# A change to a kernel

A Trainium2 kernel in Tile for eight cores. Each change is traced through the code before it is run; then its result is given, and at the end why.

## The inputs

From the reference program:

~~~python
kernel_name = 'mk_xattn_seq_d1_seqx_r4_e59146'
~~~

The reference program's inputs, by name, type and shape, before any split over the cores:

~~~text
x: bfloat16 [8, 512, 256]
ctx_1024: bfloat16 [8, 1601, 256]
L0_xattn_Wq: bfloat16 [256, 256]
L0_xattn_bq: bfloat16 [256]
L0_xattn_Wk: bfloat16 [256, 256]
L0_xattn_bk: bfloat16 [256]
L0_xattn_Wv: bfloat16 [256, 256]
L0_xattn_bv: bfloat16 [256]
L0_xattn_Wo: bfloat16 [256, 256]
L0_xattn_bo: bfloat16 [256]
L0_xattn_ln_g: bfloat16 [256]
L0_xattn_ln_b: bfloat16 [256]
~~~

## The kernel

This version passes the check below.

~~~python
from concourse import mybir
from concourse.libnrt import PhysicalAddress, logical_to_physical_core_id
from concourse.masks import make_identity
from concourse.kernels.custom_comms.operand import get_peer_info
BF = mybir.dt.bfloat16
F32 = mybir.dt.float32
U32 = mybir.dt.uint32
ALU = mybir.AluOpType
ACTF = mybir.ActivationFunctionType
ET = mybir.EngineType
N = 512
D = 256
S = 1601
KT = 13
TAIL = S - 12 * 128
SAFE = 64.0
SPLITS = [(0, 2), (2, 1), (3, 1)]
def input_shard_spec():
    b = ("core_a", "core_b", "hbm")
    return {"x": (b, None, None), "ctx_1024": (b, None, None)}
def kernel(tc, ins, outs):
    nc = tc.nc
    out = outs[0]
    x, ctx = ins["x"], ins["ctx_1024"]
    W = {k: ins["L0_xattn_" + k] for k in ("Wq", "bq", "Wk", "bk", "Wv", "bv", "Wo", "bo", "ln_g", "ln_b")}
    with (
        tc.sbuf_pool(name="const", bufs=1) as cp,
        tc.sbuf_pool(name="ptile", bufs=32) as pp,
        tc.sbuf_pool(name="work", bufs=3) as wp,
        tc.psum_pool(name="ps", bufs=3) as sps,
        tc.psum_pool(name="pa", bufs=1) as aps,
        tc.psum_pool(name="pm", bufs=1) as mps,
    ):
        every = cp.tile([128, 8, 4, D], BF, name="every")
        with tc.collective(replica_groups=[list(range(8))], shared_outs=[every[:]], sems=len(SPLITS)) as cc:
            body(tc, nc, cc, out, x, ctx, W, every, cp, pp, wp, sps, aps, mps)
def body(tc, nc, cc, out, x, ctx, W, every, cp, pp, wp, sps, aps, mps):
    x_sb = cp.tile([128, 4, D], BF, name="x_sb")
    c_sb = cp.tile([128, KT, D], BF, name="c_sb")
    wq_sb = cp.tile([128, 2, D], BF, name="wq_sb")
    wk_sb = cp.tile([128, 2, D], BF, name="wk_sb")
    wv_sb = cp.tile([128, 2, D], BF, name="wv_sb")
    brow = cp.tile([1, 2, 16, 32], BF, name="brow")
    bv_b = cp.tile([128, D], BF, name="bv_b")
    g_b = cp.tile([128, D], BF, name="g_b")
    b_b = cp.tile([128, D], BF, name="b_b")
    wo_p = cp.tile([128, 4, D], BF, name="wo_p")
    xs = x[0].rearrange("(p t) d -> p t d", t=4)
    cmain = ctx[0][0:1536, :].rearrange("(p t) d -> p t d", t=12)
    zb = cp.tile([128, 512], BF, name="zb")
    setup = tc.manual_schedule(engines={ET.Pool, ET.DVE})
    setup.__enter__()
    nc.vector.memset(brow[:, 0].rearrange("p h d -> p (h d)").bitcast(U32), 0)
    nc.vector.memset(brow[:, 1].rearrange("p h d -> p (h d)").bitcast(U32), 0x3F803F80)
    nc.vector.memset(zb[:, 0:256].bitcast(U32), 0)
    nc.gpsimd.dma_start(out=brow[:, 0, :, 0:16], in_=W["bq"][:].rearrange("(o h d) -> o h d", o=1, d=16))
    nc.gpsimd.dma_start(out=brow[:, 1, :, 0:16], in_=W["bk"][:].rearrange("(o h d) -> o h d", o=1, d=16))
    nc.sync.dma_start(out=x_sb[:, 0:2], in_=xs[:, 0:2])
    nc.scalar.dma_start(out=wq_sb[:], in_=W["Wq"][:, :].rearrange("(k p) n -> p k n", p=128))
    nc.sync.dma_start(out=c_sb[:, 0:2], in_=cmain[:, 0:2])
    nc.scalar.dma_start(out=wk_sb[:], in_=W["Wk"][:, :].rearrange("(k p) n -> p k n", p=128))
    nc.sync.dma_start(out=c_sb[:, 2:4], in_=cmain[:, 2:4])
    nc.sync.dma_start(out=c_sb[:, 4:8], in_=cmain[:, 4:8])
    nc.sync.dma_start(out=c_sb[:, 8:12], in_=cmain[:, 8:12])
    nc.sync.dma_start(out=c_sb[0:TAIL, 12], in_=ctx[0][1536:S, :])
    nc.sync.dma_start(out=x_sb[:, 2:4], in_=xs[:, 2:4])
    nc.sync.dma_start(out=wv_sb[:], in_=W["Wv"][:, :].rearrange("(k p) n -> p k n", p=128))
    nc.sync.dma_start(out=bv_b[:], in_=W["bv"][:].partition_broadcast(128))
    ident = cp.tile([128, 128], BF, name="ident")
    make_identity(nc, ident[:])
    wqp = cp.tile([128, 2, 16, 32], BF, name="wqp")
    wkp = cp.tile([128, 2, 16, 32], BF, name="wkp")
    warm = cp.tile([128, 8], F32, name="warm")
    nc.vector.memset(warm[:], 0.0)
    nc.scalar.activation(warm[:], warm[:], ACTF.Exp)
    nc.vector.memset(wqp[:].rearrange("p k h d -> p (k h d)").bitcast(U32), 0)
    nc.vector.memset(wkp[:].rearrange("p k h d -> p (k h d)").bitcast(U32), 0)
    v_t = [cp.tile([128, 2, 16, 32], BF, name=f"v_p{i}") for i in range(7)]
    nc.vector.memset(zb[:, 256:512].bitcast(U32), 0)
    for t in range(7):
        nc.gpsimd.memset(v_t[t][:, 0:2 if t < 6 else 1, :, 16:32], 1.0)
    nc.gpsimd.memset(wo_p[:], 0.0)
    bo_sel = cp.tile([128, 4], BF, name="bo_sel")
    nc.gpsimd.memset(bo_sel[:], 0.0)
    for j in range(4):
        nc.vector.tensor_reduce(bo_sel[:, j:j + 1], ident[:, 32 * j:32 * j + 32], axis=mybir.AxisListType.X, op=ALU.max)
    kx = [cp.tile([128, 16], BF, name=f"kx{g}") for g in range(4)]
    vx = cp.tile([16, 16, 32], BF, name="vx")
    px = [cp.tile([16, N], BF, name=f"px{i}") for i in range(2)]
    for g in range(4):
        nc.gpsimd.memset(kx[g][:], 0.0)
    ones_c = cp.tile([128, 1], BF, name="ones_c")
    nc.gpsimd.memset(ones_c[:], 1.0)
    mhalf = cp.tile([128, 4], F32, name="mhalf")
    nc.gpsimd.memset(mhalf[:], -0.5)
    wsrc = W["Wo"][:, :].rearrange("(g j d) n -> j d g n", j=4, d=16)
    for j in range(4):
        nc.sync.dma_start(out=wo_p[32 * j:32 * j + 16], in_=wsrc[j])
    nc.sync.dma_start(out=wo_p[16:17, 0, :], in_=W["bo"][:].unsqueeze(0))
    nc.sync.dma_start(out=g_b[:], in_=W["ln_g"][:].partition_broadcast(128))
    nc.sync.dma_start(out=b_b[:], in_=W["ln_b"][:].partition_broadcast(128))
    setup.__exit__(None, None, None)
    def wpad(dst, src, h0, h1):
        nc.vector.tensor_copy(dst[:, :, h0:h1, 0:16], src[:].rearrange("p k (h d) -> p k h d", d=16)[:, :, h0:h1])
    xT = [cp.tile([128, 2, 2, 128], BF, name=f"xT{i}") for i in range(2)]
    QT, KTt, cT = {}, {}, {}
    bias_f = cp.tile([128, 2, 4], F32, name="bias_f")
    def bank(shape, dt=F32, early=False):
        if early == "acc":
            flat = acc_t[:].rearrange("p a b -> p (a b)")
            if dt == BF:
                flat = flat.bitcast(BF)
            n = 1
            for d in shape[1:]:
                n *= d
            flat = flat[:, 0:n]
            if len(shape) == 2:
                return flat
            if len(shape) == 3:
                return flat.rearrange("p (a b) -> p a b", a=shape[1])
            return flat.rearrange("p (a b c) -> p a b c", a=shape[1], b=shape[2])
        if early:
            return sps.tile(shape, dt, name="s", tag="s", padded_shape=None)
        return mps.tile(shape, dt, name="m", tag="m")
    def bias_cols():
        ps = bank([128, 2, 4])
        for i in range(2):
            for g in range(4):
                nc.tensor.matmul(ps[:, i, g:g + 1], lhsT=brow[0:1, i, 4 * g:4 * g + 4, :], rhs=ident[0:1, 0:1], start=True, stop=True)
        nc.vector.tensor_copy(bias_f[:], ps[:])
    def x_transpose(t0, nt, early=False):
        ps = bank([128, 2, nt, 128], BF, early)
        for k in range(2):
            for t in range(nt):
                nc.tensor.transpose(ps[:, k, t, :], x_sb[:, t0 + t, 128 * k:128 * k + 128], ident[:])
        nc.vector.tensor_copy(xT[t0 // 2][:], ps[:])
    def q_proj(g, t0, nt, early=False, mid=None):
        ps = bank([128, nt * 128], F32, early)
        for c in range(nt // 2):
            for k in range(2):
                nc.tensor.matmul(ps[:, 256 * c:256 * c + 256], lhsT=wqp[:, k, 4 * g:4 * g + 4, :], rhs=xT[t0 // 2 + c][:, k],
                                 start=(k == 0), stop=(k == 1))
        if mid:
            mid()
        dst = cp.tile([128, nt * 128], BF, name=f"QT{g}_{t0}")
        for t in range(nt):
            QT[g, t0 + t] = (dst, t)
        nc.vector.tensor_scalar(dst[:], ps[:], bias_f[:, 0, g:g + 1], 0.25, op0=ALU.add, op1=ALU.mult)
    def c_transpose(t0, nt, early=False, eng="dve"):
        ps = bank([128, 2, nt, 128], BF, early)
        for k in range(2):
            for t in range(nt):
                rows = TAIL if t0 + t == 12 else 128
                nc.tensor.transpose(ps[:, k, t, 0:rows], c_sb[0:rows, t0 + t, 128 * k:128 * k + 128], ident[0:rows, 0:rows])
        if t0 == 12:
            dst = cp.tile([128, 2, 129], BF, name="cT12")
            cT[12] = (dst, 0)
            for k in range(2):
                nc.vector.tensor_copy(dst[:, k, 0:128].rearrange("p (a b) -> p a b", a=2), ps[:, k, :, 0:64].to_broadcast([128, 2, 64]))
            nc.vector.tensor_copy(dst[:, :, 128:129], ps[:, :, 0, 64:65])
            return
        w = 128
        dst = cp.tile([128, 2, nt, w], BF, name=f"cT{t0}")
        for t in range(nt):
            cT[t0 + t] = (dst, t)
        nc.vector.tensor_copy(dst[:], ps[:, :, :, 0:w])
    def k_proj(g, t0, nt, early=False, eng="dve"):
        cols = (nt - 1) * 128 + (TAIL if t0 + nt == KT else 128)
        ps = bank([128, cols], F32, early)
        t = 0
        while t < nt:
            src, o = cT[t0 + t]
            m = 1
            while t + m < nt and cT[t0 + t + m][0] is src:
                m += 1
            c0, c1 = t * 128, min(cols, (t + m) * 128)
            for k in range(2):
                rhs = src[:, k, 64:129] if t0 + t == 12 else src[:, k, o:o + m]
                nc.tensor.matmul(ps[:, c0:c1], lhsT=wkp[:, k, 4 * g:4 * g + 4, :], rhs=rhs, start=(k == 0), stop=(k == 1))
            t += m
        kt = cp.tile([128, cols], BF, name=f"KT{g}_{t0}")
        for t in range(nt):
            KTt[g, t0 + t] = (kt, t)
        dst = kt[:]
        hp = tc.high_priority()
        hp.__enter__()
        if eng == "act":
            nc.scalar.activation(dst, ps[:], ACTF.Identity, bias=bias_f[:, 1, g:g + 1])
        else:
            nc.vector.tensor_scalar(dst, ps[:], bias_f[:, 1, g:g + 1], None, op0=ALU.add)
        hp.__exit__(None, None, None)
        if t0 == 12:
            nc.vector.tensor_tensor(kx[g][:, 4 * g:4 * g + 4], bo_sel[:], kt[:, 64:65].to_broadcast([128, 4]), op=ALU.mult)
    def v_proj(t0, nt, early=False):
        ps = bank([128, nt, D], F32, early)
        for t in range(nt):
            src, o = cT[t0 + t]
            for k in range(2):
                nc.tensor.matmul(ps[:, t], lhsT=src[:, k, 0:128] if t0 == 12 else src[:, k, o], rhs=wv_sb[:, k], start=(k == 0), stop=(k == 1))
        for t in range(nt):
            nc.vector.tensor_tensor(v_t[t0 // 2][:, t, :, 0:16], ps[:, t].rearrange("p (h d) -> p h d", d=16),
                                    bv_b[:].rearrange("p (h d) -> p h d", d=16), op=ALU.add)
    def v_last():
        ps = bank([128, D])
        for k in range(2):
            nc.tensor.matmul(ps[0:16], lhsT=cT[12][0][:, k, 128:129].to_broadcast([128, 16]), rhs=wv_sb[:, k], start=(k == 0), stop=(k == 1))
        row = wp.tile([16, D], F32, name="vrow", tag="vrow")
        nc.vector.tensor_tensor(row[:], ps[0:16], bv_b[0:16], op=ALU.add)
        mask = ident[0:16, 0:16].unsqueeze(2).to_broadcast([16, 16, 16])
        nc.vector.tensor_tensor(vx[:, :, 0:16], row[:].rearrange("p (h d) -> p h d", d=16), mask, op=ALU.mult)
        nc.vector.tensor_copy(vx[:, :, 16:32], mask)
    def x_scores(lot):
        ps = sps.tile([128, 2, 512], F32, name="s", tag="s")
        for t in (0, 2):
            for i in range(2):
                qt, o = QT[2 * lot + i, t]
                nc.tensor.matmul(ps[0:16, 0, 128 * t:128 * t + 256], lhsT=kx[2 * lot + i][:], rhs=qt[:, 128 * o:128 * o + 256],
                                 start=(i == 0), stop=(i == 1))
        nc.scalar.activation(px[lot][:], ps[0:16, 0], ACTF.Exp)
    def dummy(n, k=1):
        ps = mps.tile([128, 512], F32, name="m", tag="m")
        for _ in range(k):
            nc.tensor.matmul(ps[0:32, 0:n], lhsT=zb[:, 0:32], rhs=zb[:, 0:n], start=True, stop=True)
    def warm_pe(n, k):
        for _ in range(k):
            nc.tensor.matmul(acc_t[0:32].rearrange("p a b -> p (a b)")[:, 0:n], lhsT=zb[:, 0:32], rhs=zb[:, 0:n], start=True, stop=True)
    acc_t = aps.tile([128, 2, 256], F32, name="acc")
    sched = tc.manual_schedule(engines={ET.PE, ET.Activation, ET.DVE})
    sched.__enter__()
    warm_pe(256, 10)
    wpad(wqp, wq_sb, 0, 4)
    wpad(wkp, wk_sb, 0, 4)
    x_transpose(0, 2, early=True)
    warm_pe(256, 1)
    c_transpose(0, 2, early=True)
    q_proj(0, 0, 2, early=True, mid=bias_cols)
    k_proj(0, 0, 2, early=True, eng="act")
    warm_pe(256, 1)
    c_transpose(2, 2)
    warm_pe(256, 1)
    def rest_pads():
        wpad(wqp, wq_sb, 4, 16)
        wpad(wkp, wk_sb, 4, 16)
    done = {("q", 0), ("k", 0, 0), ("k", 0, 1), ("k", 0, 2), ("k", 0, 3)}
    def T(f, *a):
        return (f, a)
    def run_task(t):
        f, a = t
        f(*a)
        if f is q_proj and a[1] == 0:
            done.add(("q", a[0]))
        if f is k_proj:
            k_square(*a[0:2])
            for i in range(a[2]):
                done.add(("k", a[0], a[1] + i))
        if f is v_proj:
            for i in range(a[1]):
                done.add(("v", a[0] + i))
        if f is v_last:
            done.add("vx")
        if f is x_scores:
            done.add(("x", a[0]))
    A = "acc"
    plan = {
        0: [T(k_proj, 0, 2, 2), T(c_transpose, 4, 4, A)],
        1: [T(k_proj, 0, 4, 4), T(c_transpose, 8, 4, A)],
        2: [T(k_proj, 0, 8, 4), T(c_transpose, 12, 1, A)],
        3: [T(rest_pads), T(k_proj, 0, 12, 1), T(x_transpose, 2, 2, A), T(v_proj, 0, 2)],
        4: [T(q_proj, 1, 0, 4, A), T(v_proj, 2, 2)],
        5: [T(k_proj, 1, 0, 4, A), T(v_proj, 4, 2)], 6: [T(k_proj, 1, 4, 4, A), T(v_proj, 6, 2)], 7: [T(v_proj, 8, 2, A), T(k_proj, 1, 12, 1)],
        8: [T(v_proj, 10, 2)], 9: [T(k_proj, 1, 8, 4)], 10: [T(v_proj, 12, 1), T(q_proj, 0, 2, 2)],
        11: [T(q_proj, 2, 0, 4), T(v_last)], 12: [T(k_proj, 2, 0, 4), T(x_scores, 0)], 13: [T(k_proj, 2, 12, 1)],
        14: [T(k_proj, 2, 4, 4)], 16: [T(k_proj, 2, 8, 4)], 17: [T(q_proj, 3, 0, 4)], 18: [T(k_proj, 3, 12, 1)], 19: [T(k_proj, 3, 0, 4)],
        20: [T(x_scores, 1)], 21: [T(k_proj, 3, 4, 4)], 23: [T(k_proj, 3, 8, 4)],
    }
    attnT = {(g, t0): cp.tile([128, nt * 128], BF, name=f"at{g}_{t0}") for t0, nt in SPLITS for g in range(4)}
    def p_tile(nk, w):
        return pp.tile([128, 2, nk, w], BF, name=f"p{nk}", tag="p")
    def score(g, q0, w, kt0, nk, hp, p=None):
        ps = sps.tile([128, 2, 512], F32, name="s", tag="s")
        if p is None:
            p = p_tile(nk, w)
        for i in range(nk):
            for hh in range(2):
                j = 2 * hp + hh
                kt, ko = KTt[g, kt0 + i]
                qt, qo = QT[g, q0 // 128]
                nc.tensor.matmul(ps[:, hh, i * w:(i + 1) * w], lhsT=kt[32 * j:32 * j + 32, ko * 128:ko * 128 + 128],
                                 rhs=qt[32 * j:32 * j + 32, qo * 128:qo * 128 + w], start=True, stop=True, tile_position=(32 * j, 0))
        nc.scalar.activation(p[:].rearrange("p h k w -> p h (k w)"), ps[:, :, 0:nk * w], ACTF.Exp)
        return p
    def score_tail(g, q0, w, p=None):
        ps = sps.tile([128, 2, 512], F32, name="s", tag="s")
        if p is None:
            p = p_tile(1, w)
        kt, _ = KTt[g, 12]
        qt, qo = QT[g, q0 // 128]
        for j in range(4):
            c = 64 * (j % 2)
            nc.tensor.matmul(ps[c:c + 64, j // 2, 0:w], lhsT=kt[32 * j:32 * j + 32, 0:64],
                             rhs=qt[32 * j:32 * j + 32, qo * 128:qo * 128 + w], start=True, stop=True, tile_position=(32 * j, c))
        nc.scalar.activation(p[:, :, 0], ps[:, :, 0:w], ACTF.Exp)
        return p
    def score_unit(u, tiles=(None, None)):
        s, q0, w, g, kt0, nk = u
        if kt0 == 12:
            return [score_tail(g, q0, w, tiles[0])]
        return [score(g, q0, w, kt0, nk, hp, tiles[hp]) for hp in range(2)]
    late = []
    def av(g, acc, q0, w, kt0, i, ptiles):
        if kt0 == 12:
            for j in range(4):
                c = 64 * (j % 2)
                nc.tensor.matmul(acc[32 * j:32 * j + 32], lhsT=v_t[6][c:c + 64, 0, 4 * g + j, :], rhs=ptiles[0][c:c + 64, j // 2, 0],
                                 start=False, stop=False, tile_position=(c, 32 * j))
            nc.tensor.matmul(acc, lhsT=vx[:, 4 * g:4 * g + 4, :], rhs=px[g // 2][:, q0:q0 + w], start=False, stop=True)
            return
        for j in range(4):
            nc.tensor.matmul(acc[32 * j:32 * j + 32], lhsT=v_t[(kt0 + i) // 2][:, (kt0 + i) % 2, 4 * g + j, :],
                             rhs=ptiles[j // 2][:, j % 2, i], start=(kt0 + i == 0), stop=False, tile_position=(0, 32 * j))
    def finish(g, acc, q0, w):
        at = attnT[g, q0 // 128]
        nb = w // 32
        tr = wp.tile([128, nb, 32], F32, name=f"tr{nb}", tag="tr")
        nc.vector.transpose(tr[:].rearrange("p b c -> p (b c)"), acc)
        rec = wp.tile([128, nb], F32, name=f"rec{nb}", tag="rec")
        nrm = wp.tile([128, nb, 32], BF, name=f"nrm{nb}", tag="nrm")
        late.append(lambda: nc.vector.reciprocal(rec[:], tr[:, :, 16]))
        late.append(lambda: nc.vector.tensor_tensor(nrm[:], tr[:], rec[:].unsqueeze(2).to_broadcast([128, nb, 32]), op=ALU.mult))
        late.append(lambda: nc.vector.transpose(at[:], nrm[:].rearrange("p b c -> p (b c)")))
    def run_late(k=99):
        while late and k > 0:
            late.pop(0)()
            k -= 1
    def ep_mm(o, t, t0, part):
        if part == 0:
            nc.tensor.matmul(o[:, t], lhsT=ident[:], rhs=x_sb[:, t0 + t], start=True, stop=False)
        for g in (0, 1) if part == 0 else (2, 3) if part == 1 else (2,):
            nc.tensor.matmul(o[:, t], lhsT=attnT[g, t0][:, t * 128:(t + 1) * 128], rhs=wo_p[:, g], start=False, stop=(g == 3))
    def ep_tail(s, t0, nt, o, last):
        st = wp.tile([128, 2, 6], F32, name="st", tag="st")
        mv = wp.tile([128, 2, 2], F32, name="mv", tag="mv")
        rs = wp.tile([128, 2], F32, name="rs", tag="rs")
        ve = wp.tile([128, 2], F32, name="ve", tag="ve")
        if last:
            for t in range(nt):
                nc.tensor.matmul(o[:, t], lhsT=attnT[3, t0][:, t * 128:(t + 1) * 128], rhs=wo_p[:, 3], start=False, stop=True)
            r = o
        else:
            r = wp.tile([128, 2, D], F32, name="r", tag="r")
            with tc.high_priority():
                nc.vector.tensor_copy(r[:, 0:nt], o[:, 0:nt])
        for t in range(nt):
            nc.vector.bn_stats(st[:, t], r[:, t])
            nc.vector.bn_aggr(mv[:, t], st[:, t])
        nc.vector.tensor_scalar(ve[:, 0:nt], mv[:, 0:nt, 1], 1e-5, None, op0=ALU.add)
        nc.gpsimd.tensor_tensor(rs[:, 0:nt], ve[:, 0:nt], mhalf[:, 0:nt], op=ALU.pow)
        us = []
        for t in range(nt):
            u = wp.tile([128, D], F32, name="u", tag="u")
            nc.vector.scalar_tensor_tensor(u[:], r[:, t], mv[:, t, 0:1], g_b[:], op0=ALU.subtract, op1=ALU.mult)
            us.append(u)
        for t in range(nt):
            nc.vector.scalar_tensor_tensor(every[:, 0, t0 + t], us[t][:], rs[:, t:t + 1], b_b[:], op0=ALU.mult, op1=ALU.add)
    kabs = cp.tile([128, 4, 512], BF, name="kabs")
    qsq = cp.tile([128, 4, 512], BF, name="qsq")
    kk = cp.tile([128, 4], BF, name="kk")
    ksq = cp.tile([128, 4, S], BF, name="ksq")
    def k_square(g, t):
        kt = KTt[g, t][0]
        n = kt.shape[-1]
        nc.gpsimd.tensor_tensor(ksq[:, g, t * 128:t * 128 + n], kt[:], kt[:], op=ALU.mult)
    def k_fold(g):
        m = kabs[:, g]
        nc.vector.tensor_tensor(m, ksq[:, g, 0:512], ksq[:, g, 512:1024], op=ALU.max)
        nc.vector.tensor_tensor(m, m, ksq[:, g, 1024:1536], op=ALU.max)
        nc.vector.tensor_tensor(m[:, 0:TAIL], m[:, 0:TAIL], ksq[:, g, 1536:S], op=ALU.max)
        for h in (256, 128, 64):
            nc.vector.tensor_tensor(m[:, 0:h], m[:, 0:h], m[:, h:2 * h], op=ALU.max)
    def q_square(g):
        for t in range(0, 4, 2):
            qt, o = QT[g, t]
            nc.gpsimd.tensor_tensor(qsq[:, g, t * 128:t * 128 + 256], qt[:, o * 128:o * 128 + 256], qt[:, o * 128:o * 128 + 256], op=ALU.mult)
    def k_sumsq():
        nc.vector.tensor_reduce(kk[:], kabs[:, :, 0:64], axis=mybir.AxisListType.X, op=ALU.max)
    good = cp.tile([128, 1], BF, name="good")
    flag = cp.tile([1, 1], mybir.dt.int32, name="flag")
    def bound_a():
        ps = mps.tile([128, 512], F32, name="m", tag="m")
        for g in range(4):
            for t in range(4):
                c = 16 * t + 4 * g
                nc.tensor.matmul(ps[:, c:c + 4], lhsT=qsq[:, g, 128 * t:128 * t + 128], rhs=bo_sel[:], start=True, stop=True)
            nc.tensor.matmul(ps[:, 64 + 4 * g:68 + 4 * g], lhsT=kk[:, g:g + 1].to_broadcast([128, 128]), rhs=bo_sel[:], start=True, stop=True)
        qn = wp.tile([128, 16], F32, name="qn", tag="qn")
        nc.vector.tensor_reduce(qn[:], ps[:, 0:64].rearrange("p (t h) -> p h t", t=4), axis=mybir.AxisListType.X, op=ALU.max)
        nc.vector.tensor_tensor(qn[:], qn[:], ps[:, 64:80], op=ALU.mult)
        nc.vector.tensor_scalar(qn[:], qn[:], SAFE * SAFE, None, op0=ALU.is_le)
        with nc.allow_low_precision(reason="counts up to 16 are exact in bf16"):
            nc.vector.tensor_reduce(good[:], qn[:], axis=mybir.AxisListType.X, op=ALU.add)
    def bound_b():
        ps = mps.tile([128, 512], F32, name="m", tag="m")
        nc.tensor.matmul(ps[0:1, 0:1], lhsT=good[:], rhs=ones_c[:], start=True, stop=True)
        nc.vector.tensor_scalar(flag[:], ps[0:1, 0:1], 2047.5, None, op0=ALU.is_lt)
    unsafe = []
    GUARDED = [ET.PE, ET.Activation, ET.DVE, ET.Pool, ET.SP]
    def bound_c():
        v = nc.values_load(flag[:], engines=GUARDED, min_val=0, max_val=1)
        unsafe.append(v)
    def true_max(g, bank, xp):
        for t in range(4):
            qt, o = QT[g, t]
            neg = xp.tile([128, 4, 32], BF, name="neg")
            nc.vector.memset(neg[:], 0.0)
            mx = xp.tile([128, 4, 13], F32, name="mx")
            for j in range(4):
                for i in range(13):
                    kt, ko = KTt[g, i]
                    n = TAIL if i == 12 else 128
                    ps = bank[:, 256:256 + n]
                    nc.tensor.matmul(ps, lhsT=qt[32 * j:32 * j + 32, o * 128:o * 128 + 128],
                                     rhs=kt[32 * j:32 * j + 32, ko * 128:ko * 128 + n], start=True, stop=True, tile_position=(32 * j, 0))
                    nc.vector.tensor_reduce(mx[:, j, i:i + 1], ps, axis=mybir.AxisListType.X, op=ALU.max)
            m1 = xp.tile([128, 4], F32, name="m1")
            nc.vector.tensor_reduce(m1[:], mx[:], axis=mybir.AxisListType.X, op=ALU.max)
            nc.vector.tensor_scalar(neg[:, :, 16], m1[:], -1.0, None, op0=ALU.mult)
            ps = bank[:, 256:320].bitcast(BF)
            nc.tensor.transpose(ps, neg[:].rearrange("p j c -> p (j c)"), ident[:])
            nc.vector.tensor_tensor(qt[:, o * 128:o * 128 + 128], qt[:, o * 128:o * 128 + 128], ps, op=ALU.add)
    def exact(bank, xp):
        w = SPLITS[0][1] * 128
        vtail = xp.tile([128, 16, 32], BF, name="vtail")
        nc.vector.memset(vtail[:], 1.0)
        for k in range(2):
            nc.tensor.matmul(bank[0:TAIL, 0:D], lhsT=cT[12][0][:, k, 64:129], rhs=wv_sb[:, k], start=(k == 0), stop=(k == 1))
        nc.vector.tensor_tensor(vtail[0:TAIL, :, 0:16], bank[0:TAIL, 0:D].rearrange("p (h d) -> p h d", d=16),
                                bv_b[0:TAIL].rearrange("p (h d) -> p h d", d=16), op=ALU.add)
        for g in range(4):
            acc = xp.tile([128, 256], F32, name="accx")
            true_max(g, bank, xp)
            for i in range(13):
                rows = TAIL if i == 12 else 128
                p = xp.tile([128, 4, w], BF, name="px")
                kt, ko = KTt[g, i]
                qt, qo = QT[g, 0]
                for j in range(4):
                    ps = bank[0:rows, 256:256 + w]
                    nc.tensor.matmul(ps, lhsT=kt[32 * j:32 * j + 32, ko * 128:ko * 128 + rows],
                                     rhs=qt[32 * j:32 * j + 32, qo * 128:qo * 128 + w], start=True, stop=True, tile_position=(32 * j, 0))
                    nc.scalar.activation(p[0:rows, j], ps, ACTF.Exp)
                pa = bank[:, 256:256 + w]
                for j in range(4):
                    v = vtail[0:rows, 4 * g + j, :] if i == 12 else v_t[i // 2][:, i % 2, 4 * g + j, :]
                    nc.tensor.matmul(pa[32 * j:32 * j + 32], lhsT=v, rhs=p[0:rows, j],
                                     start=True, stop=True, tile_position=(0, 32 * j))
                if i == 0:
                    nc.vector.tensor_copy(acc[:, 0:w], pa)
                else:
                    nc.vector.tensor_tensor(acc[:, 0:w], acc[:, 0:w], pa, op=ALU.add)
            den = xp.tile([128, 256], F32, name="denx")
            rec = xp.tile([128, 256], F32, name="recx")
            nc.vector.stream_shuffle(den[:, 0:w], acc[:, 0:w], [16] * 32)
            nc.vector.reciprocal(rec[:, 0:w], den[:, 0:w])
            nc.vector.tensor_tensor(attnT[g, 0][:], acc[:, 0:w], rec[:, 0:w], op=ALU.mult)
    orow = out[:, :, :].rearrange("b (p t) d -> p b t d", t=4)
    def ship(s, t0, nt):
        tl = slice(t0, t0 + nt)
        for arm in tc.SwitchCoreId([ET.Pool, ET.SP], n=128):
            rank = arm.logical % 8
            base = arm.logical - rank
            if rank:
                peer = get_peer_info(arm.pa, _pa(arm, base))
                cc.remote_dma(every[:, rank, tl], every[:, 0, tl], remote_sem=cc.sems[s], pid=peer.peer_pid,
                              routing_id=peer.peer_routing_id, dma_engine_mask=peer.peer_dma_mask)
            else:
                if s == 0:
                    cc.wait_entry_barrier(synchronizes=[every[:]])
                inc = 0
                for r in range(1, 8):
                    inc += get_peer_info(_pa(arm, base + r), arm.pa).peer_dma_mask.bit_count()
                cc.wait_inc(cc.sems[s], inc, acquire=[every[:]])
                for t in range(t0, t0 + nt):
                    nc.sync.dma_start(out=orow[:, :, t], in_=every[:, :, t])
    LAG = 2
    GUARD = 31
    HALF = 950
    units = []
    for s, (t0, nt) in enumerate(SPLITS):
        w = nt * 128
        step = 512 // w
        for g in range(4):
            for kt0 in list(range(0, 12, step)) + [12]:
                units.append((s, t0 * 128, w, g, kt0, 1 if kt0 == 12 else step))
    pend = []
    accs = {}
    ships = []
    live = [False]
    def pop_kt():
        (s, q0, w, g, kt0, nk), pt, i = pend[0]
        if kt0 + i == 0:
            if s and g % 2 == 0:
                live[0] = True
                accs[g] = mps.tile([128, 512], F32, name="m", tag="m")[:, 0:w]
            else:
                accs[g] = acc_t[:, 0, 0:w]
        av(g, accs[g], q0, w, kt0, i, pt)
        if kt0 == 12:
            finish(g, accs[g], q0, w)
            if g % 2 == 0:
                live[0] = False
            if g == 3 and s < len(SPLITS) - 1:
                ships.append([4, s])
        pend[0][2] += 1
        if i + 1 == nk:
            pend.pop(0)
        return w
    def cols(t):
        f, a = t
        if f is c_transpose or f is x_transpose:
            return 256 * a[1]
        if f is q_proj or f is k_proj:
            return 256 * a[2]
        if f is v_proj:
            return 512 * a[1]
        if f is v_last:
            return 512
        if f is x_scores:
            return 1024
        return 0
    after = {
        3: [T(k_square, 0, 0)], 15: [T(k_fold, 0)], 20: [T(k_fold, 1)], 21: [T(q_square, g) for g in range(4)], 24: [T(k_fold, 2)],
        26: [T(k_fold, 3), T(k_sumsq)], 28: [T(bound_a)], 29: [T(bound_b)], 30: [T(bound_c)],
    }
    hold = [0]
    epi = []
    def run_unit(n):
        u = units[n]
        s, q0, w, g, kt0, nk = u
        assert ("q", g) in done and ("k", g, kt0 + nk - 1) in done, u
        pend.append([u, score_unit(u), 0])
        bg = list(plan.get(n, []))
        work = sum(cols(t) for t in bg)
        if s == 0 and n > 5 and work < 600:
            k = (700 if kt0 == 12 else 1280) - work - (0 if kt0 == 12 or hold[0] else 512)
            if k >= 128:
                dummy(min(512, k), max(1, k // 512))
        had = set(done)
        for t in bg:
            run_task(t)
        run_late(3)
        for f, a in after.get(n, []):
            f(*a)
        for e in ships:
            e[0] -= 1
        if n >= GUARD and kt0 < 12 and not epi and ships and ships[0][0] <= 0 and not live[0]:
            e = ships.pop(0)[1]
            o = mps.tile([128, 2, D], F32, name="m", tag="m")
            epi.extend((e, t, part, o) for t in range(SPLITS[e][1]) for part in range(2))
        ep = bool(epi) and kt0 < 12
        if ep:
            e, t, part, o = epi.pop(0)
            ep_mm(o, t, SPLITS[e][0], part)
            if not epi:
                ep_tail(e, *SPLITS[e], o, False)
                ship(e, *SPLITS[e])
        pops = min(2, (1700 - work) // 512) if kt0 < 12 else 0
        if s:
            pops = 1 if ep else max(pops, 1)
        if n == 28:
            pops = 1
        if hold[0]:
            hold[0] -= 1
            pops = 0
        while pops > 0 and n >= 8 and len(pend) > LAG:
            if n < GUARD and pend[0][0][0]:
                break
            of, kt, nk = pend[0][0][0], pend[0][0][4], pend[0][0][5]
            if of and kt == 0 and pend[0][0][3] % 2 == 0 and (epi or ep):
                break
            if not all(("v", kt + k) in had for k in range(nk)) or kt == 12 and not {"vx", ("x", pend[0][0][3] // 2)} <= had:
                break
            for _ in range(nk):
                pop_kt()
            pops -= 1
            if kt == 12 and of == 0:
                hold[0] = 1
                break
    last = len(SPLITS) - 1
    for n in range(GUARD):
        run_unit(n)
    run_late()
    bank = mps.tile([128, 512], F32, name="m", tag="m")
    state = [list(e) for e in pend], [list(e) for e in ships], dict(accs), live[0], hold[0]
    def arm_body(arm):
        pend[:], ships[:] = [list(e) for e in state[0]], [list(e) for e in state[1]]
        accs.clear()
        accs.update(state[2])
        live[0], hold[0] = state[3:]
        if arm == 1:
            while not pend[0][0][0]:
                pop_kt()
            run_late()
            with tc.sbuf_pool(name="exact", bufs=1) as xp:
                exact(bank, xp)
            for lot in range(2):
                x_scores(lot)
            for u, pt, i in pend:
                assert i == 0
                score_unit(u, pt)
        for n in range(GUARD, len(units)):
            run_unit(n)
        while pend:
            pop_kt()
        run_late()
        o = mps.tile([128, 2, D], F32, name="m", tag="m")
        ep_mm(o, 0, SPLITS[last][0], 0)
        ep_mm(o, 0, SPLITS[last][0], 2)
        ep_tail(last, *SPLITS[last], o, True)
        ship(last, *SPLITS[last])
    with tc.If(unsafe[0] < 1, preferred_fallthrough_block=True) as safe:
        arm_body(0)
    with safe.Else():
        arm_body(1)
    sched.__exit__(None, None, None)
def _pa(arm, logical):
    return PhysicalAddress.from_phys(logical_to_physical_core_id(logical, arm.node_id_4), node_id=arm.node_id_4)
~~~

## The check

Each version is built for the chip and then run in the instruction-level simulator with its race detector on. The run must end, and the outputs must be finite and agree with the reference within bounds. A version can fail by a data race, a semaphore race, a deadlock, NaN or inf, wrong values, a read of memory that it has not written, or a refusal by the build. The simulator fills memory that was never written with NaN and refuses most reads of bytes that still belong to an earlier tile. Tile gives a tile its slot at its first write; tiles of one tag take their slots in the order in which the code first writes them, while other ready work may be reordered; a deadlock over slots is found when the kernel is built.

## Change 1, to the kernel above

~~~diff
--- before.py
+++ after.py
@@ -267,8 +267,8 @@
         2: [T(k_proj, 0, 8, 4), T(c_transpose, 12, 1, A)],
         3: [T(rest_pads), T(k_proj, 0, 12, 1), T(x_transpose, 2, 2, A), T(v_proj, 0, 2)],
         4: [T(q_proj, 1, 0, 4, A), T(v_proj, 2, 2)],
-        5: [T(k_proj, 1, 0, 4, A), T(v_proj, 4, 2)], 6: [T(k_proj, 1, 4, 4, A), T(v_proj, 6, 2)], 7: [T(v_proj, 8, 2, A), T(k_proj, 1, 12, 1)],
-        8: [T(v_proj, 10, 2)], 9: [T(k_proj, 1, 8, 4)], 10: [T(v_proj, 12, 1), T(q_proj, 0, 2, 2)],
+        5: [T(k_proj, 1, 0, 4, A), T(v_proj, 4, 2)], 6: [T(v_proj, 6, 2, A)], 7: [T(k_proj, 1, 4, 4), T(v_proj, 8, 2, A)],
+        8: [T(v_proj, 10, 2), T(k_proj, 1, 12, 1)], 9: [T(k_proj, 1, 8, 4)], 10: [T(v_proj, 12, 1), T(q_proj, 0, 2, 2)],
         11: [T(q_proj, 2, 0, 4), T(v_last)], 12: [T(k_proj, 2, 0, 4), T(x_scores, 0)], 13: [T(k_proj, 2, 12, 1)],
         14: [T(k_proj, 2, 4, 4)], 16: [T(k_proj, 2, 8, 4)], 17: [T(q_proj, 3, 0, 4)], 18: [T(k_proj, 3, 12, 1)], 19: [T(k_proj, 3, 0, 4)],
         20: [T(x_scores, 1)], 21: [T(k_proj, 3, 4, 4)], 23: [T(k_proj, 3, 8, 4)],
@@ -565,7 +565,7 @@
                 ship(e, *SPLITS[e])
         pops = min(2, (1700 - work) // 512) if kt0 < 12 else 0
         if s:
-            pops = 1 if ep else max(pops, 1)
+            pops = 0 if kt0 == 12 else 1 if ep else max(pops, 1)
         if n == 28:
             pops = 1
         if hold[0]:
~~~

### Trace

1. Hunk 1 edits `plan` entries 6, 7 and 8. `v_proj(6,2)` moves from the `m` PSUM bank to `acc_t`; `k_proj(1,4,4)` moves from unit 6 to 7; `k_proj(1,12,1)` moves from 7 to 8, both still in bank `m`. Hunk 2 gives `pops = 0` on tail units (`kt0 == 12`) of splits 1 and 2. It touches the life of `p` tiles (32 slots), `acc_t`/`m` ownership, `ships`, `epi` and `hold`.

2. Is each K tile ready? Split 0 has 7 units per g: unit 9 is g=1, kt0=4; unit 11 is kt0=8; unit 13 is the tail. The assert needs `("k",1,5)` before unit 9, and unit 7 adds 4 to 7. Unit 13 needs `("k",1,12)`, added at unit 8. `x_scores(0)` at unit 12 reads `kx[1]`, written at unit 8. All precede their reads.

3. Does `v_proj(6,2,A)` fit `acc_t`? The third parameter is `early`, so `bank([128,2,256],F32,"acc")` takes all 512 fp32 of the bank and views it as 2x256. Tenants run: unit 5 `k_proj(1,0,4,A)`, unit 6 this one, unit 7 `v_proj(8,2,A)`, each read by DVE before the next PE write in traced order, which Tile tracks. The t=1 `start` clears bits, not t=0's finished data, as the Trainium skill's PSUM page states. No pop happens below n=8, so no accumulation is overwritten.

4. Pops in split 0: unit 8 work is now 1024+256=1280, and (1700-1280)//512=0, one pop fewer than before. Cumulative pops P: n=9:1, 10:2, 14:3, 15:5, 16:6, 17:7 (tail g0, `hold`=1), 18:7, 19:8, 21:9, 22:11, 23:12, 24:14 (tail g1, hold), 25:14, 26:16, 28:17, 29:19, 30:21 (tail g2, hold=1). The old sequence, started one ahead, also reaches 16 at n=26. Thus the state copied at GUARD is unchanged: units 21 to 30.

5. Can 32 `p` slots run out, so a score waits on an av later in PE order? At unit 14, units 2..14 are live: 8+1+12+1+2=24. At unit 24 with P=12: 2+1+12+1+8=24. At unit 26 with P=14: 12+1+12=25. All stay below 32.

6. The v gates: unit 5 popped at n=16 needs v 10 and 11, from n=8; unit 6 at n=17 needs `vx` (n=11) and `("x",0)` (n=12). Both hold.

7. Safe arm. n=31 is held anyway; P=23, 25, 27 at 32, 33, 34. At n=35 the new zero leaves 27; n=36 pops unit 27, appends `[4,0]`, sets hold; n=37 pops none. n=38 pops 28 and 29, so `live` is true in `m`. n=39 none. At n=40 the counter is 0 but `live` blocks it, then 30 and 31 pop and g0 finishes. n=41 takes `o`; four parts run at 41, 42, 44, 45, with ship(0) at 45. P=36 then, and unit 36 (even g) takes `m` only at n=46, after `ep_tail` read `o`.

8. Second ship: n=46 P=38, 48:40, 49:42, 50:44, where unit 43 appends `[4,1]`. Units 44 to 47 pop at 52 and 53, so `live` is false at n=54. Parts run at 54 and 56, ship(1) at 56; unit 52 takes `m` at 58. At n=59 units 54 to 59 remain and the drain empties them before the last `o`. Is any shipment lost? No: splits 0, 1 and `last` each ship once.

9. Do attnT columns precede `ep_mm`? g3 of split 0 finishes at n=36 and its three `late` operations run at 37; split 1 finishes at 50, late at 51. Both precede 41 and 54. The largest live `p` count found after GUARD is about 19.

10. Exact arm: it drains 21 to 27, appending `[4,0]`. n=32 pops 28, 29; n=33 pops 30, 31; parts run at 34, 36, 37, 38. Unit 43 pops at 45; at 49 `live` delays the ship, unit 47 pops, parts run at 50 and 52. `LAG` only delays pops. Again `m` never has two tenants.

11. `k_square` and `kx` writes follow their `kt` writes in the same call, and `k_fold(1)` comes at 20.

12. The riskiest new access is `o` versus the even-g accumulator in `m` with shifted pops; `not live[0]` and `(epi or ep)` keep them apart in both arms. No fault was found, so a pass is forecast.

Verdict before the run: it passes the check (chance of passing: 93 in 100).

### Result

The version deadlocked.

~~~text
concourse.bass_interp.DeadlockException: Deadlock detected!
Tile p4_1410 (needed by I-1419, InstActivation from kernel.py::290) is waiting for a slot of tag 'p' of pool 'ptile' (bufs=32); all of that tag's slots are held by p1_1051, p1_1215, p1_1336, p2_1012, p2_1019, p2_857, p2_864, p2_893, p2_900, p2_925, p2_932, p2_953, p2_960, p2_992, p2_999, p4_1060, p4_1071, p4_1116, p4_1127, p4_1157, p4_1168, p4_1222, p4_1233, p4_1260, p4_1271, p4_1298, p4_1309, p4_1343, p4_1354, p4_1374, p4_1385, p4_1399.
Tile s_1471 (needed by I-1473, InstMatmult from kernel.py::288) is waiting for a slot of tag 's' (without tag= or offset=, a tile's tag is its name) of pool 'ps' (bufs=3); all of that tag's slots are held by s_1409, s_1453, s_1460.
If the tiles on a line above must be live at the same time, raise bufs= for their tag or give some of them another tag.
Core 0, ins I-1459, InstActivation from kernel.py::302 deadlocked waiting for instruction I-1419, InstActivation from kernel.py::290 to start in instruction I-1459
Core 0, ins I-1470, InstActivation from kernel.py::290 deadlocked waiting for instruction I-1459, InstActivation from kernel.py::302 to start in instruction I-1470
Core 0, ins I-1474, InstMatmult from kernel.py::288 deadlocked waiting for instruction I-1473, InstMatmult from kernel.py::288 to start in instruction I-1474
Core 0, ins I-1475, InstMatmult from kernel.py::288 deadlocked waiting for instruction I-1474, InstMatmult from kernel.py::288 to start in instruction I-1475
Core 0, ins I-1477, InstMatmult from kernel.py::288 deadlocked waiting for instruction I-1476, InstMatmult from /opt
~~~

## Trying a fix

The first line lists 32 holders: 19 tiles of units 21 to 30, written before tc.If and also read in the Else arm, so pops in the safe arm free none; and 13 of units 31 to 38. p4_1410 is unit 38's second tile. PE stops at s_1471, unit 40's second score: s_1409, s_1453 and s_1460 are taken. Unit 31's av comes after it. Zero pops at tails 31 and 35 delay it; moving k_proj(1,12,1) to unit 8 removes a pop, leaving hold 1 at GUARD instead of 0. Restoring tail pops alone still sticks at 43: unit 36 cannot pop while epi runs. One repair is to keep the old pace through split 1. Unit 7 precedes all pops; limiting the zero to the last split keeps the rest. More bufs would cost scarce SBUF.

~~~diff
--- before.py
+++ after.py
@@ -268,6 +268,6 @@
         3: [T(rest_pads), T(k_proj, 0, 12, 1), T(x_transpose, 2, 2, A), T(v_proj, 0, 2)],
         4: [T(q_proj, 1, 0, 4, A), T(v_proj, 2, 2)],
-        5: [T(k_proj, 1, 0, 4, A), T(v_proj, 4, 2)], 6: [T(v_proj, 6, 2, A)], 7: [T(k_proj, 1, 4, 4), T(v_proj, 8, 2, A)],
-        8: [T(v_proj, 10, 2), T(k_proj, 1, 12, 1)], 9: [T(k_proj, 1, 8, 4)], 10: [T(v_proj, 12, 1), T(q_proj, 0, 2, 2)],
+        5: [T(k_proj, 1, 0, 4, A), T(v_proj, 4, 2)], 6: [T(v_proj, 6, 2, A)], 7: [T(k_proj, 1, 4, 4), T(v_proj, 8, 2, A), T(k_proj, 1, 12, 1)],
+        8: [T(v_proj, 10, 2)], 9: [T(k_proj, 1, 8, 4)], 10: [T(v_proj, 12, 1), T(q_proj, 0, 2, 2)],
         11: [T(q_proj, 2, 0, 4), T(v_last)], 12: [T(k_proj, 2, 0, 4), T(x_scores, 0)], 13: [T(k_proj, 2, 12, 1)],
         14: [T(k_proj, 2, 4, 4)], 16: [T(k_proj, 2, 8, 4)], 17: [T(q_proj, 3, 0, 4)], 18: [T(k_proj, 3, 12, 1)], 19: [T(k_proj, 3, 0, 4)],
@@ -566,5 +566,5 @@
         pops = min(2, (1700 - work) // 512) if kt0 < 12 else 0
         if s:
-            pops = 0 if kt0 == 12 else 1 if ep else max(pops, 1)
+            pops = 0 if kt0 == 12 and s == last else 1 if ep else max(pops, 1)
         if n == 28:
             pops = 1
~~~

Pops reach 21 at GUARD with hold 0, then 32 after unit 37, so unit 38 fits in the 13 free slots. At 43 a fourteenth tile waits only for unit 36's pop, which PE reaches. In split 2 the zero tails leave fewer than 13 live arm tiles. The second ship uses m at 52 and 53 in the safe arm, 50 and 52 in the other, between even-g accumulators. The chief risk is slot behaviour not printed. Chance of passing: 90 in 100.

The patched version passed the check.

The run confirms that the patched version gets its slots; it was not run on a chip. The patch cures the fault for the check, giving up zero pops on split 1's tails and the move to unit 8. Neither hunk was tested alone. At tail 31 of change 1 the carried `hold[0]` of 1 already gives zero pops, so there the new zero adds no delay; at tail 35 it does. "fewer than 13 live arm tiles" is false: unit 44's second tile is a fourteenth, until unit 37 pops. Dropping `hold[0] = 1` is another place.

## Why change 1 failed

The rule, from Tile, is that a tile is released only after all its accessors, and those in the Else arm count: `pop_kt()` and `score_unit(u, pt)` in `arm_body(1)`. Before the change, the safe arm entered with `hold[0]` 0, popped unit 21 at n=31 and unit 31 at n=37, and asked for exactly 13 slots at unit 38.

On a chip. The build stops while the instructions are being ordered, so no program exists and nothing reaches a chip.

The trace in hindsight. Step 5 stopped at unit 26, and step 9 said "The largest live `p` count found after GUARD is about 19". Step 5's counts hold, because a pop before the `If` does free its tiles; step 9 carried that over to pops inside the arm, where 19 is what stays held before any tile of unit 31 onwards is added.

Step 4 is also false: "The old sequence, started one ahead, also reaches 16 at n=26. Thus the state copied at GUARD is unchanged". The old count reaches 16 at n=25 and 18 at n=26, and pops the g2 tail at n=29, so its hold is spent at n=30. The pending units agree, but `hold[0]` is 0 there and 1 here, and it is part of the copied state.

Step 1 is false where it says "both still in bank `m`": unit 6 had `T(k_proj, 1, 4, 4, A)`, in `acc_t`, and unit 7 now has `T(k_proj, 1, 4, 4)`, in `m`. Only `k_proj(1,12,1)` was in `m` before. The deadlock does not come from this.

Step 7's pop sequence is right, but no slots were counted along it. Step 10's pops for the exact arm are right too; the slots ran out in the safe arm.

To carry over. When a change delays pops around an `If`, count the tag's slots inside the arm with every tile that the other arm also touches held to the end. Compare all the carried state at the branch, `hold[0]` included, and not only the pending list.
